# A change to a kernel

A Trainium2 kernel in raw Bass. Each change is traced through the code before it is run; then its result is given, and at the end why.

## The inputs

The reference program's inputs, by name, type and shape:

~~~text
x: float32 [4, 128, 64, 64]
L0_conv_g_w: float32 [64, 128]
L0_conv_g_b: float32 [64]
L0_conv_theta_w: float32 [64, 128]
L0_conv_theta_b: float32 [64]
L0_conv_phi_w: float32 [64, 128]
L0_conv_phi_b: float32 [64]
L0_conv_W_w: float32 [128, 64]
L0_conv_W_b: float32 [128]
L1_conv_Wq: float32 [128, 128]
L1_conv_bq: float32 [128]
L1_conv_Wk: float32 [128, 128]
L1_conv_bk: float32 [128]
L1_conv_Wv: float32 [128, 128]
L1_conv_bv: float32 [128]
~~~

## The kernel

This version passes the check below. Parts that the changes do not touch are left out, as marked.

~~~python
from contextlib import ExitStack
import concourse.bass as bass
from concourse import mybir
ALU = mybir.AluOpType
ACT = mybir.ActivationFunctionType
AX = mybir.AxisListType
F32 = mybir.dt.float32
F32R = mybir.dt.float32r
P = 128
QB = 512
KT = 128
TPG = 2
GC = TPG * QB
SUB = QB // P
HI_BUFS, LO_BUFS = 4, 2
LAG = 2
PIECES_AT = [2 if s in (9, 11) else 1 if s < 14 else 0 for s in range(16)]
TURN_PIECES_AT = [1] * 12 + [2, 2, 0, 0]
TAKE_AT = 2
DEN_AT = 4
RDEN_AT = 6
OUT_AT = 8
FINISH_AT = (9, 7)
PHI_AT, G_AT = 1, 8
K_AT, V_AT = 10, 12
NEXT_Q_AT = 14
DIAG_AT = 14
ROW_AT = 15
POOL_ADDS = (2, 4, 6, 8, 10, 12)
POOL_SPLITS = (3, 5, 8, 10, 13)
class Step:
    def __init__(self, layer, b, i, i_known, prev, nxt, more, blocks, pieces_per_block, turn_pieces):
        self.layer, self.b, self.i, self.prev, self.nxt = layer, b, i, prev, nxt
        self.parity = i_known % 2
        self.g = b * (2 * blocks) + layer * blocks + i
        self.nth = b * blocks + i
        per_image = 2 * blocks * pieces_per_block + turn_pieces
        self.turn = nxt == 1 and layer == 0
        at_turn = b * per_image + blocks * pieces_per_block
        if self.turn:
            self.pieces = at_turn
        elif nxt == layer:
            self.pieces = b * per_image + layer * (blocks * pieces_per_block + turn_pieces) + (i + 1) * pieces_per_block
        else:
            self.pieces = (b + 1) * per_image
        self.next_q = None
        if i_known < blocks - 2:
            self.next_q = (layer, b, i + 2)
        elif more and layer == 1:
            self.next_q = (0, b + 1, i_known + 2 - blocks)
        elif i_known == blocks - 2 and layer == 0:
            self.next_q = (1, b, 0)
        self.kv = layer == 0 and i_known > 0
        self.phi_g = layer == 1 and more
def build(nc, x, wT_theta, b_theta, wT_phi, b_phi, wT_g, b_g, wT_out, b_out,
          wT_q, b_q, w_k, b_k, wT_v, b_v, ident, out):
    B, C, N = x.shape
    IC = wT_theta.shape[1]
    assert C == P and 2 * IC == P and N % (2 * QB) == 0
    BLOCKS = N // QB
    TILES = N // KT
    GROUPS = TILES // TPG
    PIECES = SUB * (N // GC)
    TURN_PIECES = SUB
    PER_IMAGE = 2 * BLOCKS * PIECES + TURN_PIECES
    assert GROUPS == len(PIECES_AT) and sum(PIECES_AT) == PIECES == sum(TURN_PIECES_AT)
    assert BLOCKS == 8 and LAG == 2 and POOL_ADDS[0] > 0 and POOL_ADDS[-1] < GROUPS - 2
    VSTEP = 2 * IC + 2
    TPC = QB // KT
    SCALES = (1.0, float(C) ** -0.5)
    DVE_ADDS = [s for s in range(GROUPS) if s not in POOL_ADDS]
    DVE_SPLITS = [s for s in range(GROUPS) if s not in POOL_SPLITS]
    CONSTS = 19
    KEY_PAIRS = N // GC
    pieces = [(t, kk * GC, GC, kk) for kk in range(KEY_PAIRS) for t in range(SUB)]
    turn_pieces = pieces[:-SUB] + [(t, N - GC, QB, KEY_PAIRS - 1) for t in range(SUB)]
    last_pieces = [(t, N - QB, QB, KEY_PAIRS) for t in range(SUB)]
    with ExitStack() as ctx:
        def sb(name, shape, dt=F32):
            return ctx.enter_context(nc.sbuf_tensor(name, shape, dt))
        def sem(name):
            return ctx.enter_context(nc.semaphore(name))
        mid = nc.dram_tensor("mid", [B, C, N], F32, kind="Internal").ap()
        scores = ctx.enter_context(nc.psum_tensor("scores", [P, 2, GC], F32))
        rough = ctx.enter_context(nc.psum_tensor("rough", [P, GC], F32))
        acc_out = ctx.enter_context(nc.psum_tensor("acc_out", [P, 2, QB], F32))
# ... lines 87 to 92 left out
        mid_new = sb("mid_new", [P, 2, QB])
        x_kv = sb("x_kv", [P, QB])
        x_q = sb("x_q", [P, QB])
        x_res = sb("x_res", [P, QB])
        q_stage = sb("q_stage", [P, QB], F32R)
        q_whole = sb("q_whole", [P, QB])
        qry_a = sb("qry_a", [P, 2, QB], F32R)
        qry_b = sb("qry_b", [P, 2, QB], F32R)
        whole = sb("whole", [P, 2, QB])
        probs = sb("probs", [P, 2, GC])
        probs_hi = sb("probs_hi", [P, HI_BUFS, GC], F32R)
        probs_lo = sb("probs_lo", [P, LO_BUFS, GC], F32R)
        diag = sb("diag", [P, 2, QB], F32R)
        piece_max = sb("piece_max", [P, SUB, KEY_PAIRS + 1])
        query_max = sb("query_max", [P, SUB])
        sums = sb("sums", [P, 2, GC])
        sums_pool = sb("sums_pool", [P, GC])
# ... lines 110 to 116 left out
        wt_phi = sb("wt_phi", [P, P])
        wt_g = sb("wt_g", [P, IC])
# ... lines 119 to 121 left out
        wt_v = sb("wt_v", [P, C])
# ... lines 123 to 128 left out
        TH_B, PHI_B, OUT_B, Q_B, K_B, V_B, K_S = (vec[:, i:i + 1] for i in range(7))
        g_bias = sb("g_bias", [P, 2])
        def first_image(c):
            place = probs if c < BLOCKS // 2 else sums
            return place[:].rearrange("p a (h c) -> p (a h) c", c=QB)[:, c % (BLOCKS // 2)]
# ... lines 134 to 139 left out
        s_xkv = sem("s_xkv")
        s_xq = sem("s_xq")
        s_xres = sem("s_xres")
        p_q, h_q, l_q = sem("p_q"), sem("h_q"), sem("l_q")
        p_phi, h_phi, l_phi = sem("p_phi"), sem("h_phi"), sem("l_phi")
        p_g, h_g, l_g = sem("p_g"), sem("h_g"), sem("l_g")
        h_k, l_k = sem("h_k"), sem("l_k")
        p_v, h_v, l_v = sem("p_v"), sem("h_v"), sem("l_v")
        s_q_hi = sem("s_q_hi")
        s_settled = {nc.gpsimd: sem("s_settled_pool"), nc.sync: sem("s_settled_sp")}
        s_rough = sem("s_rough")
        s_reduced = sem("s_reduced")
        s_qmax = sem("s_qmax")
# ... lines 153 to 170 left out
        s_done = sem("s_done")
        s_mid = sem("s_mid")
        s_stored = sem("s_stored")
        def cols(t, i, n=QB):
            return t[:, bass.ds(i * n, n)] if not isinstance(i, int) else t[:, i * n:(i + 1) * n]
        def image(t, b):
            return t[b] if isinstance(b, int) else t[bass.ds(b, 1)].rearrange("a c n -> (a c) n")
        def settle(eng):
            eng.sem_inc(s_settled[eng], 1)
        def rd(ap):
            return ap.bitcast(F32)
        def g_part(c, lo):
            at = cols(g_vals, c, TPC * VSTEP).rearrange("p (t c) -> p t c", c=VSTEP)
            return at[:, :, IC + 1:2 * IC + 1] if lo else at[:, :, 0:IC]
# ... lines 185 to 190 left out
        def run_layer(eng, b, layer, prev, more, block):
            def step(i, i_known):
                nxt = layer if i_known < BLOCKS - 1 else (1 if layer == 0 else 0 if more else None)
                st = Step(layer, b, i, i_known, layer if i_known else prev, nxt, more,
                          BLOCKS, PIECES, TURN_PIECES)
                block(st)
            step(0, 0)
            with eng.Fori(0, 2) as j:
# ... lines 199 to 202 left out
        def run_all(eng, turn, block):
            run_layer(eng, 0, 0, None, True, block)
            with eng.Fori(0, B - 1) as b:
                turn(b)
                run_layer(eng, b, 1, None, True, block)
                run_layer(eng, b + 1, 0, 1, True, block)
            turn(B - 1)
            run_layer(eng, B - 1, 1, None, False, block)
# ... lines 211 to 220 left out
        def before(st):
            nth = st.nth - 1
            return st.prev, st.g - 1, nth, 1 - st.parity
        def end_of_layer0(b):
            return 0, b * (2 * BLOCKS) + BLOCKS - 1, b * BLOCKS + BLOCKS - 1, 1
        block = ctx.enter_context(nc.Block())
        @block.sync
        def _(sp):
            for h, place in enumerate((probs, sums)):
# ... lines 230 to 252 left out
            def store_mid(b, i, parity):
                settle(sp)
                sp.dma_start(cols(image(mid, b), i), mid_new[:, parity]).then_inc(s_mid, 16)
            def store_out(b, i):
                settle(sp)
                sp.dma_start(cols(image(out, b), i), result[:]).then_inc(s_stored, 16)
            def block_program(st):
                if st.phi_g:
                    sp.wait_ge(p_phi, (st.b + 1) * BLOCKS + st.i)
                    sp.wait_ge(p_g, (st.b + 1) * BLOCKS + st.i)
                    settle(sp)
                    sp.dma_start(x_kv[:], cols(image(x, st.b + 1), st.i)).then_inc(s_xkv, 16)
                if st.next_q:
                    load_q(st.g + 2, *st.next_q)
                if st.prev is not None:
                    sp.wait_ge(s_done, st.g + 2)
                    if st.prev != st.layer:
                        store_out(st.b - 1, BLOCKS - 1)
                    elif st.prev == 1:
                        store_out(st.b, st.i - 1)
                    else:
                        store_mid(st.b, st.i - 1, 1 - st.parity)
                load_residual(st.g, st.layer, st.b, st.i)
            def turn(b):
                _, g, _, parity = end_of_layer0(b)
                load_q(g + 2, 1, b, 1)
                sp.wait_ge(s_done, g + 3)
                store_mid(b, BLOCKS - 1, parity)
# ... lines 281 to 289 left out
        def _(pe):
            mm = nc.tensor.matmul
            def project(place, w, src, done):
                mm(place, w[:], src, start=True, stop=True).then_inc(done, 1)
            def project_keys(place, w, src, done):
                width = w.shape[1]
                for k in range(TPC):
                    last = mm(place[:, k * width:(k + 1) * width], src[:, k * KT:(k + 1) * KT], w[:],
                              start=True, stop=True)
                last.then_inc(done, 1)
            def next_queries(g, layer, place):
                pe.wait_ge(s_xq, 16 * g + 16)
                project(place, (wt_theta, wt_q)[layer], x_q[:], p_q)
            def rough_piece(layer, piece, place):
                t, k0, width, _ = piece
                keys = (phi_a, k_hi)[layer]
                for c in range(0, width, QB):
                    last = mm(place[:, c:c + QB], q_stage[:, t * P:(t + 1) * P],
                              keys[:, k0 + c:k0 + c + QB], start=True, stop=True)
                last.then_inc(s_rough, 1)
            def shift_row(g, parity):
                pe.wait_ge(s_diag, g + 1)
                pe.wait_ge(s_done, g + 1)
                mm(acc_out[:, parity], ones_r[:], diag[:, parity], start=True, stop=True).then_inc(s_row, 1)
            def score_group(layer, g, parity, s):
                pe.wait_ge(s_probs, (g * GROUPS + s) * 2 + 2)
                qa, qb = qry_a[:, parity], qry_b[:, parity]
                for h in range(TPG):
                    k = slice((s * TPG + h) * KT, (s * TPG + h + 1) * KT)
                    place = scores[:, s % 2, h * QB:(h + 1) * QB]
                    if layer == 0:
                        mm(place, phi_a[:, k], qa, start=True, stop=False)
                        last = mm(place, phi_b[:, k], qb, start=False, stop=True)
                    else:
                        mm(place, k_hi[:, k], qa, start=True, stop=False)
                        mm(place, k_lo[:, k], qa, start=False, stop=False)
                        mm(place, k_hi[:, k], qb, start=False, stop=False)
                        last = mm(place, ones_r[:], diag[:, parity], start=False, stop=True)
                last.then_inc(s_scores, 1)
            def value_group(layer, b, g, nth, parity, s):
                if s == 0:
                    pe.wait_ge(s_done, g + 1)
                wait_split(pe, layer, b, nth, s)
                for h in range(TPG):
                    tile = s * TPG + h
                    hi = probs_hi[:, s % HI_BUFS, h * QB:(h + 1) * QB]
                    lo = probs_lo[:, s % LO_BUFS, h * QB:(h + 1) * QB]
                    o = acc_out[:, parity]
                    mm(o, values(layer, tile, False), hi, start=tile == 0, stop=False)
                    mm(o, values(layer, tile, True), hi, start=False, stop=False)
                    last = mm(o, values(layer, tile, False), lo, start=False, stop=tile == TILES - 1)
                last.then_inc(s_used, 1)
# ... lines 342 to 363 left out
            for c in range(BLOCKS):
# ... lines 365 to 369 left out
                if c == 1:
                    pe.wait_ge(h_q, 1)
                if c % TPG == TPG - 1:
                    for t in range(SUB):
                        m = c // TPG * SUB + t
                        pe.wait_ge(s_reduced, max(m, 1))
                        if t == 0:
                            pe.wait_ge(l_phi, c + 2)
                        place = acc_out[:].rearrange("p h c -> p (h c)") if m % 2 else rough[:]
                        rough_piece(0, pieces[m], place)
            shift_row(0, 0)
            pe.wait_ge(s_reduced, PIECES + 1)
            next_queries(1, 0, rough[:, 0:QB])
            pe.wait_ge(s_ones, 4)
            pe.wait_ge(h_g, BLOCKS)
            pe.wait_ge(l_g, BLOCKS + 1)
            def block_program(st):
                run = turn_pieces if st.turn else pieces
                at = TURN_PIECES_AT if st.turn else PIECES_AT
                m = 0
                def piece():
                    nonlocal m
                    if m == 0:
                        pe.wait_ge(h_q, st.g + 2)
                    if st.turn and run[m][0] == 0:
                        pe.wait_ge(h_k, st.b * BLOCKS + (run[m][1] + run[m][2]) // QB)
                    if st.phi_g and st.nxt == 0 and run[m][0] == 0:
                        pe.wait_ge(l_phi, (st.b + 1) * BLOCKS + (run[m][1] + run[m][2]) // QB + 1)
                    if st.phi_g and s == PHI_AT + 1:
                        pe.wait_ge(h_phi, (st.b + 1) * BLOCKS + st.i + 1)
                    if st.phi_g and s == G_AT + 1:
                        pe.wait_ge(h_g, (st.b + 1) * BLOCKS + st.i + 1)
                    if st.kv and s == V_AT + 1:
                        pe.wait_ge(h_v, st.nth)
                    pe.wait_ge(s_reduced, st.pieces + m + 1)
                    rough_piece(st.nxt, run[m], rough[:])
                    m += 1
                for s in range(GROUPS):
                    if s == ROW_AT and st.nxt == 0:
                        shift_row(st.g + 1, 1 - st.parity)
                    if s == 0:
                        pe.wait_ge(l_q, st.g + 1)
                        if st.layer == 0 and st.prev == 1:
                            pe.wait_ge(l_g, (st.b + 1) * BLOCKS + 1)
                        if st.layer == 0:
                            pe.wait_ge(s_row_sb, st.nth + 1)
                        else:
                            pe.wait_ge(s_diag, st.g + 1)
                    score_group(st.layer, st.g, st.parity, s)
                    if st.nxt is not None and at[s]:
                        piece()
                    if st.prev is not None:
                        layer, g, nth, parity = before(st)
                        if s == DEN_AT:
# ... lines 424 to 430 left out
                    elif st.prev is not None:
                        b = st.b if st.prev == st.layer else st.b - 1
                        value_group(st.prev, b, st.g - 1, st.nth - 1, 1 - st.parity, GROUPS + s - LAG)
                    if st.nxt is not None and at[s] == 2:
                        piece()
                    if s in (PHI_AT, G_AT) and st.phi_g:
                        n = (st.b + 1) * BLOCKS + st.i
                        pe.wait_ge(s_reduced, st.pieces + m + 1)
                        if s == PHI_AT:
                            pe.wait_ge(s_xkv, 16 * (n - BLOCKS) + 16)
                            project(rough[:, 0:QB], wt_phi, x_kv[:], p_phi)
                        else:
                            project_keys(rough[:, QB:GC], wt_g, x_kv[:], p_g)
                    if s == V_AT and st.kv:
                        pe.wait_ge(s_reduced, st.pieces + m + 1)
                        pe.wait_ge(s_done, st.g + 2)
                        project_keys(rough[:, QB:GC], wt_v, mid_new[:, 1 - st.parity], p_v)
                    if s == NEXT_Q_AT and st.next_q:
                        pe.wait_ge(s_reduced, st.pieces + PIECES + 1)
                        next_queries(st.g + 2, st.next_q[0], rough[:, 0:QB])
                if st.nxt is None or st.turn:
                    for s in range(GROUPS - LAG, GROUPS):
                        value_group(st.layer, st.b, st.g, st.nth, st.parity, s)
# ... lines 454 to 457 left out
            def turn(b):
                _, g, nth, parity = end_of_layer0(b)
                pe.wait_ge(s_done, g + 3)
                pe.wait_ge(h_k, nth + 1)
                pe.wait_ge(s_reduced, b * PER_IMAGE + (BLOCKS + 1) * PIECES + 1)
                banks = (rough[:, 0:QB], rough[:, QB:GC], acc_out[:, 0], acc_out[:, 1])
                for t, piece in enumerate(last_pieces):
                    rough_piece(1, piece, banks[t])
                pe.wait_ge(s_probs, (g + 1) * (2 * GROUPS) + 4)
                next_queries(g + 2, 1, scores[:, 0, 0:QB])
                project_keys(scores[:, 1, 0:QB], wt_v, mid_new[:, parity], p_v)
                pe.wait_ge(h_q, g + 3)
                pe.wait_ge(h_v, nth + 1)
                pe.wait_ge(l_k, nth + 2)
                pe.wait_ge(l_v, nth + 2)
            run_all(pe, turn, block_program)
        @block.scalar
        def _(act):
            def copy(dst, src, bias=None, scale=1.0):
                if bias is None:
                    return nc.scalar.activation(dst, src, ACT.Copy)
                return nc.scalar.activation(dst, src, ACT.Identity, bias=bias, scale=scale)
            def take_q(g, layer, src, first=False):
                act.wait_ge(p_q, g + 1)
                if not first:
                    act.wait_ge(l_q, g)
                bias = (TH_B, Q_B)[layer]
                copy(q_whole[:], src, bias)
                copy(q_stage[:], src, bias).then_inc(h_q, 1)
            def take_phi(n, c, src):
                act.wait_ge(p_phi, n + 1)
                act.wait_ge(l_phi, n + 1)
                copy(whole[0:IC, 0], src[0:IC], PHI_B[0:IC])
                copy(cols(phi_b, c)[IC:P], src[IC:P], PHI_B[IC:P])
                copy(cols(phi_a, c), src, PHI_B).then_inc(h_phi, 1)
            def take_g(n, c, src):
                act.wait_ge(p_g, n + 1)
                act.wait_ge(l_g, n + 1)
                src = src[:, 0:TPC * IC]
                copy(whole[:, 1, 0:TPC * IC], src)
                copy(g_part(c, False), src.rearrange("p (t c) -> p t c", c=IC)).then_inc(h_g, 1)
            def make_k(n, c, src):
                act.wait_ge(l_k, n + 1)
                copy(cols(k_hi, c), src, K_B, K_S)
                copy(whole[:, 0], src, K_B, K_S).then_inc(h_k, 1)
            def take_v(n, c, src):
                act.wait_ge(p_v, n + 1)
                act.wait_ge(l_v, n + 1)
                copy(whole[:, 1], src)
                copy(cols(v_vals, c), src).then_inc(h_v, 1)
            def shift_to_row(g, nth, parity):
                act.wait_ge(s_row, nth + 1)
                act.wait_ge(l_q, g + 1)
                copy(qry_b[0:IC, parity], acc_out[0:IC, parity]).then_inc(s_row_sb, 1)
            def take_output(layer, g, parity):
                act.wait_ge(s_used, (g + 1) * GROUPS + HI_BUFS)
                act.wait_ge(s_done, g + 2)
                if layer == 0:
                    copy(y_sb[0:IC + 1], acc_out[0:IC + 1, parity]).then_inc(s_y, 1)
                else:
                    copy(o_sb[:], acc_out[:, parity]).then_inc(s_y, 1)
            def exponentials(layer, prev, b, g, nth, s):
                n = g * GROUPS + s
                act.wait_ge(s_scores, n + 1)
                if s < 2:
                    act.wait_ge(s_split, splits_before(layer, b, nth) + s - 1)
                else:
                    wait_split(act, layer, b, nth, s - 2)
                last, blocks = (s - 2) % GROUPS, nth + (1 if s >= 2 else 0)
                if layer == 1 and last in POOL_ADDS:
                    act.wait_ge(s_plus, blocks * len(POOL_ADDS) + POOL_ADDS.index(last) + 1)
                elif layer == 1 or (s < 2 and prev == 1):
                    act.wait_ge(s_added, blocks * len(DVE_ADDS) + DVE_ADDS.index(last) + 1)
                nc.scalar.activation(probs[:, s % 2], scores[:, s % 2], ACT.Exp,
                                     scale=SCALES[layer]).then_inc(s_probs, 1)
                act.wait_ge(s_used, n + 1)
                nc.scalar.activation(probs_hi[:, s % HI_BUFS], scores[:, s % 2], ACT.Exp,
                                     scale=SCALES[layer]).then_inc(s_probs, 1)
            act.wait_ge(s_const, 16 * CONSTS)
            act.wait_ge(s_vec, 2)
            take_q(0, 0, rough[:, 0:QB], first=True)
            for c in range(BLOCKS):
                take_phi(c, c, scores[:, c % 2, 0:QB])
                take_g(c, c, scores[:, c % 2, QB:GC])
            shift_to_row(0, 0, 0)
            take_q(1, 0, rough[:, 0:QB])
            def block_program(st):
                for s in range(GROUPS):
                    if s == ROW_AT and st.nxt == 0:
                        shift_to_row(st.g + 1, st.nth + 1, 1 - st.parity)
                    if s == TAKE_AT and st.prev is not None:
                        layer, g, _, parity = before(st)
                        take_output(layer, g, parity)
                    exponentials(st.layer, st.prev, st.b, st.g, st.nth, s)
                    if st.phi_g:
                        n = (st.b + 1) * BLOCKS + st.i
                        if s == PHI_AT:
                            act.wait_ge(l_k, (st.b + 1) * BLOCKS + 1)
                            take_phi(n, st.i, rough[:, 0:QB])
                        if s == G_AT:
                            act.wait_ge(l_v, (st.b + 1) * BLOCKS + 1)
                            take_g(n, st.i, rough[:, QB:GC])
                    if st.kv:
                        n, c = st.nth - 1, st.i - 1
                        if s == K_AT:
                            act.wait_ge(s_done, st.g + 2)
                            act.wait_ge(l_phi, (st.b + 1) * BLOCKS + 1)
                            act.wait_ge(l_g, (st.b + 1) * BLOCKS + 1)
                            make_k(n, c, mid_new[:, 1 - st.parity])
                        if s == V_AT:
                            take_v(n, c, rough[:, QB:GC])
                    if s == NEXT_Q_AT and st.next_q:
                        take_q(st.g + 2, st.next_q[0], rough[:, 0:QB])
                if st.nxt is None or st.turn:
                    take_output(st.layer, st.g, st.parity)
            def turn(b):
                _, g, nth, parity = end_of_layer0(b)
                act.wait_ge(s_done, g + 3)
                make_k(nth, BLOCKS - 1, mid_new[:, parity])
                take_q(g + 2, 1, scores[:, 0, 0:QB])
                take_v(nth, BLOCKS - 1, scores[:, 1, 0:QB])
            run_all(act, turn, block_program)
        @block.vector
        def _(dve):
            def reduce_piece(n, piece, src):
                t, _, width, place = piece
                dve.wait_ge(s_rough, n + 1)
                nc.vector.reduce_max(piece_max[:, t, place:place + 1], src[:, 0:width], AX.X).then_inc(s_reduced, 1)
            def shift(g, parity, count, places):
                dve.wait_ge(s_reduced, count + 1)
                nc.vector.reduce_max(query_max[:], piece_max[:, :, 0:places], AX.X).then_inc(s_qmax, 1)
                dve.wait_ge(s_qmax, g + 1)
                nc.vector.tensor_tensor(
                    diag[:, parity].rearrange("p (t c) -> p t c", c=P),
                    neg_ident[:].unsqueeze(1).to_broadcast([P, SUB, P]),
                    query_max[:].unsqueeze(2).to_broadcast([P, SUB, P]), ALU.mult).then_inc(s_diag, 1)
            def split(layer, g, s):
                if layer == 0 and s in POOL_SPLITS:
                    return
                n = g * GROUPS + s
                dve.wait_ge(s_probs, 2 * n + 6)
                dve.wait_ge(s_used, n + 3)
                nc.vector.tensor_tensor(probs_lo[:, s % LO_BUFS], probs[:, s % 2], rd(probs_hi[:, s % HI_BUFS]),
                                        ALU.subtract).then_inc(s_split, 1)
            def add(nth, parity, s):
                if s not in DVE_ADDS:
                    return
                k = DVE_ADDS.index(s)
                if k == 0:
                    nc.vector.tensor_copy(sums[:, parity], probs[:, s % 2]).then_inc(s_added, 1)
                    return
                dve.wait_ge(s_added, (nth + 1) * len(DVE_ADDS) + k)
                nc.vector.tensor_tensor(sums[:, parity], sums[:, parity], probs[:, s % 2],
                                        ALU.add).then_inc(s_added, 1)
# ... lines 612 to 627 left out
            def finish(layer, g, nth, parity):
                dve.wait_ge(s_xres, 16 * g + 16)
                if layer == 0:
                    dve.wait_ge(s_wy, nth + 1)
                    dve.wait_ge(s_mid, 16 * nth + 16)
                    src, dst, bias = acc_out[:, parity], mid_new[:, parity], OUT_B
                else:
                    dve.wait_ge(s_norm, g + 1)
                    src, dst, bias = result[:], result[:], V_B
                nc.vector.scalar_tensor_tensor(out=dst, in0=src, scalar=bias, in1=x_res[:],
                                               op0=ALU.add, op1=ALU.add).then_inc(s_done, 1)
# ... lines 639 to 653 left out
            dve.wait_ge(s_small, 1)
            nc.vector.tensor_copy(K_S, rough[:, 0:1]).then_inc(s_vec, 1)
            nc.vector.tensor_tensor(OUT_B, rough[:, QB:QB + 1], vec[:, 7:8], ALU.add).then_inc(s_vec, 1)
            dve.wait_ge(s_vec, 2)
            for m, piece in enumerate(pieces):
                reduce_piece(m, piece, acc_out[:].rearrange("p h c -> p (h c)") if m % 2 else rough[:])
            shift(0, 0, PIECES, KEY_PAIRS)
            def block_program(st):
                run = turn_pieces if st.turn else pieces
                at = TURN_PIECES_AT if st.turn else PIECES_AT
                m = 0
                for s in range(GROUPS):
                    if st.prev is not None:
                        layer, g, nth, parity = before(st)
                        if s == DEN_AT + 1:
                            reciprocals(g, parity)
                        if s == RDEN_AT + 1:
                            normalise(layer, g, nth, parity)
                        if s == FINISH_AT[layer]:
                            finish(layer, g, nth, parity)
                    if s == DIAG_AT and st.nxt is not None and not st.turn:
                        shift(st.g + 1, 1 - st.parity, st.pieces + PIECES, KEY_PAIRS)
                    if st.nxt is not None and at[s]:
                        reduce_piece(st.pieces + m, run[m], rough[:])
                        m += 1
                    if s > 0:
                        split(st.layer, st.g, s - 1)
                        if st.layer == 1:
                            add(st.nth, st.parity, s - 1)
                    elif st.prev is not None:
                        layer, g, nth, parity = before(st)
                        split(layer, g, GROUPS - 1)
                        if layer == 1:
                            add(nth, parity, GROUPS - 1)
                    if st.nxt is not None and at[s] == 2:
                        reduce_piece(st.pieces + m, run[m], rough[:])
                        m += 1
                if st.nxt is None or st.turn:
                    split(st.layer, st.g, GROUPS - 1)
                    if st.layer == 1:
                        add(st.nth, st.parity, GROUPS - 1)
                    reciprocals(st.g, st.parity)
                    normalise(st.layer, st.g, st.nth, st.parity)
                    finish(st.layer, st.g, st.nth, st.parity)
            def turn(b):
                _, g, _, parity = end_of_layer0(b)
                banks = (rough[:, 0:QB], rough[:, QB:GC], acc_out[:, 0], acc_out[:, 1])
                done = b * PER_IMAGE + (BLOCKS + 1) * PIECES
                for t, piece in enumerate(last_pieces):
                    reduce_piece(done + t, piece, banks[t])
                shift(g + 1, 1 - parity, done + TURN_PIECES, KEY_PAIRS + 1)
            run_all(dve, turn, block_program)
        @block.gpsimd
        def _(pool):
            def lo_part(dst, w, hi, done):
                nc.gpsimd.tensor_tensor(dst, w, rd(hi), ALU.subtract).then_inc(done, 1)
            def split_q(g, parity, first=False):
                pool.wait_ge(h_q, g + 1)
                if not first:
                    pool.wait_ge(s_probs, (g - 1) * (2 * GROUPS) + 4)
                    settle(pool)
                nc.gpsimd.tensor_copy(qry_a[:, parity], rd(q_stage[:])).then_inc(s_q_hi, 1)
                lo_part(qry_b[:, parity], q_whole[:], q_stage[:], l_q)
            def split_phi(n, c):
                pool.wait_ge(h_phi, n + 1)
                at = cols(phi_a, c)[0:IC]
                lo_part(at, whole[0:IC, 0], at, l_phi)
# ... lines 721 to 730 left out
            def split(g, s):
                n = g * GROUPS + s
                pool.wait_ge(s_probs, 2 * n + 6)
                pool.wait_ge(s_used, n + 3)
                nc.gpsimd.tensor_tensor(probs_lo[:, s % LO_BUFS], probs[:, s % 2], rd(probs_hi[:, s % HI_BUFS]),
                                        ALU.subtract).then_inc(s_split_pool, 1)
# ... lines 737 to 746 left out
            def add(g, nth, s):
                k = POOL_ADDS.index(s)
                pool.wait_ge(s_probs, (g * GROUPS + s) * 2 + 5)
                if k == 0:
                    settle(pool)
                    nc.gpsimd.tensor_copy(sums_pool[:], probs[:, s % 2]).then_inc(s_plus, 1)
                    return
                pool.wait_ge(s_plus, (nth + 1) * len(POOL_ADDS) + k)
                nc.gpsimd.tensor_tensor(sums_pool[:], sums_pool[:], probs[:, s % 2],
                                        ALU.add).then_inc(s_plus, 1)
# ... lines 757 to 765 left out
            def block_program(st):
                if st.nxt is not None:
                    split_q(st.g + 1, 1 - st.parity)
                if st.prev == 1:
                    _, g, nth, parity = before(st)
                    fold(g, nth, parity)
                for s in range(GROUPS):
                    if s in POOL_ADDS and st.layer == 1:
                        add(st.g, st.nth, s)
                    if s in POOL_SPLITS and st.layer == 0:
                        split(st.g, s)
                    if st.kv:
                        if s == K_AT:
                            split_k(st.nth - 1, st.i - 1)
                        if s == V_AT + 1:
                            split_v(st.nth - 1, st.i - 1)
                    if s == PHI_AT + 1 and st.phi_g:
                        split_phi((st.b + 1) * BLOCKS + st.i, st.i)
                    if s == G_AT and st.phi_g:
                        split_g((st.b + 1) * BLOCKS + st.i, st.i)
                if st.nxt is None:
                    fold(st.g, st.nth, st.parity)
            def turn(b):
                _, _, nth, _ = end_of_layer0(b)
                split_k(nth, BLOCKS - 1)
                split_v(nth, BLOCKS - 1)
            run_all(pool, turn, block_program)
def kernel(x, L0_conv_g_w, L0_conv_g_b, L0_conv_theta_w, L0_conv_theta_b, L0_conv_phi_w, L0_conv_phi_b,
# ... lines 794 to 797 left out
    def turned(w):
        return np.ascontiguousarray(np.asarray(w).T)
    def column(v):
        return np.asarray(v).reshape(-1, 1)
# ... lines 802 to 814 left out
    args = {n: nc.dram_tensor(n, a.shape, mybir.dt.from_np(a.dtype), kind="ExternalInput").ap()
            for n, a in arrays.items()}
    out = nc.dram_tensor("out", arrays["x"].shape, F32, kind="ExternalOutput").ap()
# ... lines 818 to 821 left out
~~~

## The check

Each version is built for the chip and then run in the instruction-level simulator with its race detector on. The run must end, and the outputs must be finite and agree with the reference within bounds. A version can fail by a data race, a semaphore race, a deadlock, NaN or inf, wrong values, a read of memory that it has not written, or a refusal by the build. The simulator fills memory that was never written with NaN and refuses most reads of bytes that still belong to an earlier tile.

## Change 1, to the kernel above

~~~diff
--- before.py
+++ after.py
@@ -14,35 +14,28 @@
 SUB = QB // P
 HI_BUFS, LO_BUFS = 4, 2
 LAG = 2
-PIECES_AT = [2 if s in (9, 11) else 1 if s < 14 else 0 for s in range(16)]
-TURN_PIECES_AT = [1] * 12 + [2, 2, 0, 0]
+PIECES_AT = [3 if s in (6, 8, 10, 12) else 2 if s < 14 else 0 for s in range(16)]
+TURN_PIECES_AT = [2] * 14 + [0, 0]
 TAKE_AT = 2
 DEN_AT = 4
 RDEN_AT = 6
 OUT_AT = 8
 FINISH_AT = (9, 7)
-PHI_AT, G_AT = 1, 8
-K_AT, V_AT = 10, 12
-NEXT_Q_AT = 14
+PHI_AT, G_AT = 8, 10
+K_AT, V_AT = 10, 10
+NEXT_Q_AT = 12
 DIAG_AT = 14
 ROW_AT = 15
-POOL_ADDS = (2, 4, 6, 8, 10, 12)
-POOL_SPLITS = (3, 5, 8, 10, 13)
+POOL_ADDS = (2, 4, 5, 7, 8, 9, 11, 13)
+POOL_SPLITS = (5, 7, 9, 11)
 class Step:
-    def __init__(self, layer, b, i, i_known, prev, nxt, more, blocks, pieces_per_block, turn_pieces):
+    def __init__(self, layer, b, i, i_known, prev, nxt, more, blocks, pieces_per_block):
         self.layer, self.b, self.i, self.prev, self.nxt = layer, b, i, prev, nxt
         self.parity = i_known % 2
         self.g = b * (2 * blocks) + layer * blocks + i
         self.nth = b * blocks + i
-        per_image = 2 * blocks * pieces_per_block + turn_pieces
         self.turn = nxt == 1 and layer == 0
-        at_turn = b * per_image + blocks * pieces_per_block
-        if self.turn:
-            self.pieces = at_turn
-        elif nxt == layer:
-            self.pieces = b * per_image + layer * (blocks * pieces_per_block + turn_pieces) + (i + 1) * pieces_per_block
-        else:
-            self.pieces = (b + 1) * per_image
+        self.pieces = (self.g + 1) * pieces_per_block
         self.next_q = None
         if i_known < blocks - 2:
             self.next_q = (layer, b, i + 2)
@@ -60,10 +53,8 @@
     BLOCKS = N // QB
     TILES = N // KT
     GROUPS = TILES // TPG
-    PIECES = SUB * (N // GC)
-    TURN_PIECES = SUB
-    PER_IMAGE = 2 * BLOCKS * PIECES + TURN_PIECES
-    assert GROUPS == len(PIECES_AT) and sum(PIECES_AT) == PIECES == sum(TURN_PIECES_AT)
+    PIECES = SUB * BLOCKS
+    assert GROUPS == len(PIECES_AT) and sum(PIECES_AT) == PIECES == sum(TURN_PIECES_AT) + SUB
     assert BLOCKS == 8 and LAG == 2 and POOL_ADDS[0] > 0 and POOL_ADDS[-1] < GROUPS - 2
     VSTEP = 2 * IC + 2
     TPC = QB // KT
@@ -71,10 +62,8 @@
     DVE_ADDS = [s for s in range(GROUPS) if s not in POOL_ADDS]
     DVE_SPLITS = [s for s in range(GROUPS) if s not in POOL_SPLITS]
     CONSTS = 19
-    KEY_PAIRS = N // GC
-    pieces = [(t, kk * GC, GC, kk) for kk in range(KEY_PAIRS) for t in range(SUB)]
-    turn_pieces = pieces[:-SUB] + [(t, N - GC, QB, KEY_PAIRS - 1) for t in range(SUB)]
-    last_pieces = [(t, N - QB, QB, KEY_PAIRS) for t in range(SUB)]
+    pieces = [(t, c) for c in range(BLOCKS) for t in range(SUB)]
+    last_pieces = pieces[-SUB:]
     with ExitStack() as ctx:
         def sb(name, shape, dt=F32):
             return ctx.enter_context(nc.sbuf_tensor(name, shape, dt))
@@ -94,7 +83,7 @@
         x_kv = sb("x_kv", [P, QB])
         x_q = sb("x_q", [P, QB])
         x_res = sb("x_res", [P, QB])
-        q_stage = sb("q_stage", [P, QB], F32R)
+        q_stage = sb("q_stage", [P, 2, QB], F32R)
         q_whole = sb("q_whole", [P, QB])
         qry_a = sb("qry_a", [P, 2, QB], F32R)
         qry_b = sb("qry_b", [P, 2, QB], F32R)
@@ -103,7 +92,7 @@
         probs_hi = sb("probs_hi", [P, HI_BUFS, GC], F32R)
         probs_lo = sb("probs_lo", [P, LO_BUFS, GC], F32R)
         diag = sb("diag", [P, 2, QB], F32R)
-        piece_max = sb("piece_max", [P, SUB, KEY_PAIRS + 1])
+        piece_max = sb("piece_max", [P, SUB, BLOCKS])
         query_max = sb("query_max", [P, SUB])
         sums = sb("sums", [P, 2, GC])
         sums_pool = sb("sums_pool", [P, GC])
@@ -192,7 +181,7 @@
             def step(i, i_known):
                 nxt = layer if i_known < BLOCKS - 1 else (1 if layer == 0 else 0 if more else None)
                 st = Step(layer, b, i, i_known, layer if i_known else prev, nxt, more,
-                          BLOCKS, PIECES, TURN_PIECES)
+                          BLOCKS, PIECES)
                 block(st)
             step(0, 0)
             with eng.Fori(0, 2) as j:
@@ -223,6 +212,9 @@
             return st.prev, st.g - 1, nth, 1 - st.parity
         def end_of_layer0(b):
             return 0, b * (2 * BLOCKS) + BLOCKS - 1, b * BLOCKS + BLOCKS - 1, 1
+        def two_banks(m):
+            return cols(rough, m % 2)
+        four_banks = (rough[:, 0:QB], rough[:, QB:GC], acc_out[:, 0], acc_out[:, 1])
         block = ctx.enter_context(nc.Block())
         @block.sync
         def _(sp):
@@ -300,13 +292,10 @@
             def next_queries(g, layer, place):
                 pe.wait_ge(s_xq, 16 * g + 16)
                 project(place, (wt_theta, wt_q)[layer], x_q[:], p_q)
-            def rough_piece(layer, piece, place):
-                t, k0, width, _ = piece
+            def rough_piece(layer, parity, piece, place):
+                t, c = piece
                 keys = (phi_a, k_hi)[layer]
-                for c in range(0, width, QB):
-                    last = mm(place[:, c:c + QB], q_stage[:, t * P:(t + 1) * P],
-                              keys[:, k0 + c:k0 + c + QB], start=True, stop=True)
-                last.then_inc(s_rough, 1)
+                mm(place, q_stage[:, parity, t * P:(t + 1) * P], cols(keys, c), start=True, stop=True).then_inc(s_rough, 1)
             def shift_row(g, parity):
                 pe.wait_ge(s_diag, g + 1)
                 pe.wait_ge(s_done, g + 1)
@@ -370,13 +359,11 @@
                 if c == 1:
                     pe.wait_ge(h_q, 1)
                 if c % TPG == TPG - 1:
-                    for t in range(SUB):
-                        m = c // TPG * SUB + t
-                        pe.wait_ge(s_reduced, max(m, 1))
-                        if t == 0:
-                            pe.wait_ge(l_phi, c + 2)
-                        place = acc_out[:].rearrange("p h c -> p (h c)") if m % 2 else rough[:]
-                        rough_piece(0, pieces[m], place)
+                    pe.wait_ge(l_phi, c + 2)
+                    for m in range((c - 1) * SUB, (c + 1) * SUB):
+                        if m >= SUB:
+                            pe.wait_ge(s_reduced, m - SUB + 2)
+                        rough_piece(0, 0, pieces[m], four_banks[m % SUB])
             shift_row(0, 0)
             pe.wait_ge(s_reduced, PIECES + 1)
             next_queries(1, 0, rough[:, 0:QB])
@@ -384,28 +371,27 @@
             pe.wait_ge(h_g, BLOCKS)
             pe.wait_ge(l_g, BLOCKS + 1)
             def block_program(st):
-                run = turn_pieces if st.turn else pieces
                 at = TURN_PIECES_AT if st.turn else PIECES_AT
+                free_bank = acc_out[:, 1 - st.parity]
                 m = 0
                 def piece():
                     nonlocal m
+                    t, c = pieces[m]
                     if m == 0:
                         pe.wait_ge(h_q, st.g + 2)
-                    if st.turn and run[m][0] == 0:
-                        pe.wait_ge(h_k, st.b * BLOCKS + (run[m][1] + run[m][2]) // QB)
-                    if st.phi_g and st.nxt == 0 and run[m][0] == 0:
-                        pe.wait_ge(l_phi, (st.b + 1) * BLOCKS + (run[m][1] + run[m][2]) // QB + 1)
-                    if st.phi_g and s == PHI_AT + 1:
-                        pe.wait_ge(h_phi, (st.b + 1) * BLOCKS + st.i + 1)
-                    if st.phi_g and s == G_AT + 1:
-                        pe.wait_ge(h_g, (st.b + 1) * BLOCKS + st.i + 1)
-                    if st.kv and s == V_AT + 1:
-                        pe.wait_ge(h_v, st.nth)
-                    pe.wait_ge(s_reduced, st.pieces + m + 1)
-                    rough_piece(st.nxt, run[m], rough[:])
+                    if t == 0 and st.turn:
+                        pe.wait_ge(h_k, st.b * BLOCKS + c + 1)
+                    if t == 0 and st.layer == 1 and st.nxt == 0:
+                        pe.wait_ge(l_phi, (st.b + 1) * BLOCKS + c + 2)
+                    pe.wait_ge(s_reduced, st.pieces + m)
+                    rough_piece(st.nxt, 1 - st.parity, pieces[m], two_banks(m))
                     m += 1
                 for s in range(GROUPS):
                     if s == ROW_AT and st.nxt == 0:
+                        if st.next_q:
+                            pe.wait_ge(h_q, st.g + 3)
+                        elif st.kv:
+                            pe.wait_ge(h_v, st.nth)
                         shift_row(st.g + 1, 1 - st.parity)
                     if s == 0:
                         pe.wait_ge(l_q, st.g + 1)
@@ -416,8 +402,9 @@
                         else:
                             pe.wait_ge(s_diag, st.g + 1)
                     score_group(st.layer, st.g, st.parity, s)
-                    if st.nxt is not None and at[s]:
-                        piece()
+                    if st.nxt is not None:
+                        for _ in range(min(at[s], 2)):
+                            piece()
                     if st.prev is not None:
                         layer, g, nth, parity = before(st)
                         if s == DEN_AT:
@@ -431,23 +418,26 @@
                     elif st.prev is not None:
                         b = st.b if st.prev == st.layer else st.b - 1
                         value_group(st.prev, b, st.g - 1, st.nth - 1, 1 - st.parity, GROUPS + s - LAG)
-                    if st.nxt is not None and at[s] == 2:
+                    if st.nxt is not None and at[s] == 3:
                         piece()
-                    if s in (PHI_AT, G_AT) and st.phi_g:
+                    if s == PHI_AT and st.phi_g:
                         n = (st.b + 1) * BLOCKS + st.i
-                        pe.wait_ge(s_reduced, st.pieces + m + 1)
-                        if s == PHI_AT:
-                            pe.wait_ge(s_xkv, 16 * (n - BLOCKS) + 16)
-                            project(rough[:, 0:QB], wt_phi, x_kv[:], p_phi)
-                        else:
-                            project_keys(rough[:, QB:GC], wt_g, x_kv[:], p_g)
+                        pe.wait_ge(s_xkv, 16 * (n - BLOCKS) + 16)
+                        pe.wait_ge(s_done, st.g + 2)
+                        project(free_bank, wt_phi, x_kv[:], p_phi)
+                    if s == G_AT and st.phi_g:
+                        pe.wait_ge(h_phi, (st.b + 1) * BLOCKS + st.i + 1)
+                        project_keys(free_bank, wt_g, x_kv[:], p_g)
                     if s == V_AT and st.kv:
-                        pe.wait_ge(s_reduced, st.pieces + m + 1)
                         pe.wait_ge(s_done, st.g + 2)
-                        project_keys(rough[:, QB:GC], wt_v, mid_new[:, 1 - st.parity], p_v)
+                        project_keys(free_bank, wt_v, mid_new[:, 1 - st.parity], p_v)
                     if s == NEXT_Q_AT and st.next_q:
-                        pe.wait_ge(s_reduced, st.pieces + PIECES + 1)
-                        next_queries(st.g + 2, st.next_q[0], rough[:, 0:QB])
+                        pe.wait_ge(s_done, st.g + 2)
+                        if st.kv:
+                            pe.wait_ge(h_v, st.nth)
+                        if st.phi_g:
+                            pe.wait_ge(h_g, (st.b + 1) * BLOCKS + st.i + 1)
+                        next_queries(st.g + 2, st.next_q[0], free_bank)
                 if st.nxt is None or st.turn:
                     for s in range(GROUPS - LAG, GROUPS):
                         value_group(st.layer, st.b, st.g, st.nth, st.parity, s)
@@ -459,10 +449,9 @@
                 _, g, nth, parity = end_of_layer0(b)
                 pe.wait_ge(s_done, g + 3)
                 pe.wait_ge(h_k, nth + 1)
-                pe.wait_ge(s_reduced, b * PER_IMAGE + (BLOCKS + 1) * PIECES + 1)
-                banks = (rough[:, 0:QB], rough[:, QB:GC], acc_out[:, 0], acc_out[:, 1])
+                pe.wait_ge(s_reduced, (g + 2) * PIECES - SUB + 1)
                 for t, piece in enumerate(last_pieces):
-                    rough_piece(1, piece, banks[t])
+                    rough_piece(1, 1 - parity, piece, four_banks[t])
                 pe.wait_ge(s_probs, (g + 1) * (2 * GROUPS) + 4)
                 next_queries(g + 2, 1, scores[:, 0, 0:QB])
                 project_keys(scores[:, 1, 0:QB], wt_v, mid_new[:, parity], p_v)
@@ -477,13 +466,13 @@
                 if bias is None:
                     return nc.scalar.activation(dst, src, ACT.Copy)
                 return nc.scalar.activation(dst, src, ACT.Identity, bias=bias, scale=scale)
-            def take_q(g, layer, src, first=False):
+            def take_q(g, layer, parity, src, first=False):
                 act.wait_ge(p_q, g + 1)
                 if not first:
                     act.wait_ge(l_q, g)
                 bias = (TH_B, Q_B)[layer]
                 copy(q_whole[:], src, bias)
-                copy(q_stage[:], src, bias).then_inc(h_q, 1)
+                copy(q_stage[:, parity], src, bias).then_inc(h_q, 1)
             def take_phi(n, c, src):
                 act.wait_ge(p_phi, n + 1)
                 act.wait_ge(l_phi, n + 1)
@@ -535,13 +524,14 @@
                                      scale=SCALES[layer]).then_inc(s_probs, 1)
             act.wait_ge(s_const, 16 * CONSTS)
             act.wait_ge(s_vec, 2)
-            take_q(0, 0, rough[:, 0:QB], first=True)
+            take_q(0, 0, 0, rough[:, 0:QB], first=True)
             for c in range(BLOCKS):
                 take_phi(c, c, scores[:, c % 2, 0:QB])
                 take_g(c, c, scores[:, c % 2, QB:GC])
             shift_to_row(0, 0, 0)
-            take_q(1, 0, rough[:, 0:QB])
+            take_q(1, 0, 1, rough[:, 0:QB])
             def block_program(st):
+                free_bank = acc_out[:, 1 - st.parity]
                 for s in range(GROUPS):
                     if s == ROW_AT and st.nxt == 0:
                         shift_to_row(st.g + 1, st.nth + 1, 1 - st.parity)
@@ -551,12 +541,12 @@
                     exponentials(st.layer, st.prev, st.b, st.g, st.nth, s)
                     if st.phi_g:
                         n = (st.b + 1) * BLOCKS + st.i
-                        if s == PHI_AT:
+                        if s == PHI_AT + 1:
                             act.wait_ge(l_k, (st.b + 1) * BLOCKS + 1)
-                            take_phi(n, st.i, rough[:, 0:QB])
-                        if s == G_AT:
+                            take_phi(n, st.i, free_bank)
+                        if s == G_AT + 1:
                             act.wait_ge(l_v, (st.b + 1) * BLOCKS + 1)
-                            take_g(n, st.i, rough[:, QB:GC])
+                            take_g(n, st.i, free_bank)
                     if st.kv:
                         n, c = st.nth - 1, st.i - 1
                         if s == K_AT:
@@ -564,28 +554,28 @@
                             act.wait_ge(l_phi, (st.b + 1) * BLOCKS + 1)
                             act.wait_ge(l_g, (st.b + 1) * BLOCKS + 1)
                             make_k(n, c, mid_new[:, 1 - st.parity])
-                        if s == V_AT:
-                            take_v(n, c, rough[:, QB:GC])
-                    if s == NEXT_Q_AT and st.next_q:
-                        take_q(st.g + 2, st.next_q[0], rough[:, 0:QB])
+                        if s == V_AT + 1:
+                            take_v(n, c, free_bank)
+                    if s == NEXT_Q_AT + 1 and st.next_q:
+                        take_q(st.g + 2, st.next_q[0], st.parity, free_bank)
                 if st.nxt is None or st.turn:
                     take_output(st.layer, st.g, st.parity)
             def turn(b):
                 _, g, nth, parity = end_of_layer0(b)
                 act.wait_ge(s_done, g + 3)
                 make_k(nth, BLOCKS - 1, mid_new[:, parity])
-                take_q(g + 2, 1, scores[:, 0, 0:QB])
+                take_q(g + 2, 1, parity, scores[:, 0, 0:QB])
                 take_v(nth, BLOCKS - 1, scores[:, 1, 0:QB])
             run_all(act, turn, block_program)
         @block.vector
         def _(dve):
             def reduce_piece(n, piece, src):
-                t, _, width, place = piece
+                t, c = piece
                 dve.wait_ge(s_rough, n + 1)
-                nc.vector.reduce_max(piece_max[:, t, place:place + 1], src[:, 0:width], AX.X).then_inc(s_reduced, 1)
-            def shift(g, parity, count, places):
-                dve.wait_ge(s_reduced, count + 1)
-                nc.vector.reduce_max(query_max[:], piece_max[:, :, 0:places], AX.X).then_inc(s_qmax, 1)
+                nc.vector.reduce_max(piece_max[:, t, c:c + 1], src, AX.X).then_inc(s_reduced, 1)
+            def shift(g, parity):
+                dve.wait_ge(s_reduced, (g + 1) * PIECES + 1)
+                nc.vector.reduce_max(query_max[:], piece_max[:], AX.X).then_inc(s_qmax, 1)
                 dve.wait_ge(s_qmax, g + 1)
                 nc.vector.tensor_tensor(
                     diag[:, parity].rearrange("p (t c) -> p t c", c=P),
@@ -656,10 +646,9 @@
             nc.vector.tensor_tensor(OUT_B, rough[:, QB:QB + 1], vec[:, 7:8], ALU.add).then_inc(s_vec, 1)
             dve.wait_ge(s_vec, 2)
             for m, piece in enumerate(pieces):
-                reduce_piece(m, piece, acc_out[:].rearrange("p h c -> p (h c)") if m % 2 else rough[:])
-            shift(0, 0, PIECES, KEY_PAIRS)
+                reduce_piece(m, piece, four_banks[m % SUB])
+            shift(0, 0)
             def block_program(st):
-                run = turn_pieces if st.turn else pieces
                 at = TURN_PIECES_AT if st.turn else PIECES_AT
                 m = 0
                 for s in range(GROUPS):
@@ -672,10 +661,11 @@
                         if s == FINISH_AT[layer]:
                             finish(layer, g, nth, parity)
                     if s == DIAG_AT and st.nxt is not None and not st.turn:
-                        shift(st.g + 1, 1 - st.parity, st.pieces + PIECES, KEY_PAIRS)
-                    if st.nxt is not None and at[s]:
-                        reduce_piece(st.pieces + m, run[m], rough[:])
-                        m += 1
+                        shift(st.g + 1, 1 - st.parity)
+                    if st.nxt is not None:
+                        for _ in range(min(at[s], 2)):
+                            reduce_piece(st.pieces + m, pieces[m], two_banks(m))
+                            m += 1
                     if s > 0:
                         split(st.layer, st.g, s - 1)
                         if st.layer == 1:
@@ -685,8 +675,8 @@
                         split(layer, g, GROUPS - 1)
                         if layer == 1:
                             add(nth, parity, GROUPS - 1)
-                    if st.nxt is not None and at[s] == 2:
-                        reduce_piece(st.pieces + m, run[m], rough[:])
+                    if st.nxt is not None and at[s] == 3:
+                        reduce_piece(st.pieces + m, pieces[m], two_banks(m))
                         m += 1
                 if st.nxt is None or st.turn:
                     split(st.layer, st.g, GROUPS - 1)
@@ -697,11 +687,9 @@
                     finish(st.layer, st.g, st.nth, st.parity)
             def turn(b):
                 _, g, _, parity = end_of_layer0(b)
-                banks = (rough[:, 0:QB], rough[:, QB:GC], acc_out[:, 0], acc_out[:, 1])
-                done = b * PER_IMAGE + (BLOCKS + 1) * PIECES
                 for t, piece in enumerate(last_pieces):
-                    reduce_piece(done + t, piece, banks[t])
-                shift(g + 1, 1 - parity, done + TURN_PIECES, KEY_PAIRS + 1)
+                    reduce_piece((g + 2) * PIECES - SUB + t, piece, four_banks[t])
+                shift(g + 1, 1 - parity)
             run_all(dve, turn, block_program)
         @block.gpsimd
         def _(pool):
@@ -712,8 +700,8 @@
                 if not first:
                     pool.wait_ge(s_probs, (g - 1) * (2 * GROUPS) + 4)
                     settle(pool)
-                nc.gpsimd.tensor_copy(qry_a[:, parity], rd(q_stage[:])).then_inc(s_q_hi, 1)
-                lo_part(qry_b[:, parity], q_whole[:], q_stage[:], l_q)
+                nc.gpsimd.tensor_copy(qry_a[:, parity], rd(q_stage[:, parity])).then_inc(s_q_hi, 1)
+                lo_part(qry_b[:, parity], q_whole[:], q_stage[:, parity], l_q)
             def split_phi(n, c):
                 pool.wait_ge(h_phi, n + 1)
                 at = cols(phi_a, c)[0:IC]
~~~

### Trace

1. The diff, in order.
- Constants: PIECES_AT, TURN_PIECES_AT, PHI_AT/G_AT 8/10, V_AT 10, NEXT_Q_AT 12, POOL_ADDS (8 entries), POOL_SPLITS (4 entries).
- Step: `self.pieces = (self.g + 1) * pieces_per_block`. PIECES is 32, and a piece is (t, c), one 512-column bank.
- SBUF: q_stage gains a parity dimension (+2 KiB); piece_max has 8 places.
- PSUM: two_banks(m) is rough's half m % 2; four_banks adds both halves of acc_out.
- PE: prologue pieces, in-block pieces, and projections moved from rough to `free_bank = acc_out[:, 1 - st.parity]`; new waits on s_done, h_phi, h_g, h_v, h_q.
- ACT: take_phi, take_g, take_v and take_q come one step after their projection and read free_bank.
- DVE: reduce and shift counts. Pool: split_q reads q_stage by parity.

2. Counts. PIECES_AT is 3 at 6, 8, 10, 12 (12 pieces) and 2 at ten other steps (20), total 32 = 4 * 8. The turn has 14 * 2 = 28 = 32 - 4. POOL_ADDS ends at 13 < 14. All three asserts hold.

3. Is each rough bank free when a piece overwrites it? `shift` waits `(g + 1) * PIECES + 1`, so s_reduced starts one ahead. Piece m reuses the bank of m - 2, whose reduce brings the count to st.pieces + m - 2 + 2 = st.pieces + m, exactly the wait. For m = 0 the previous user is piece 30 of the block before, or t = 0 of the turn's last_pieces; both are counted by then. s_rough rises once per piece and reduce waits n + 1, with 32 pieces per block (28 + 4 at the turn), so numbering is continuous. The turn waits (g+2)*32 - 3, which means 28 pieces of that block reduced.

4. Prologue. At c = 1 pieces 0..7 run on four banks; m = 4 waits 2 (piece 0 reduced), m = 31 waits 29 (piece 27). The removed `max(m, 1)` leaves m = 0..3 with no s_reduced wait. Could DVE still be reading K_S or OUT_B from rough? ACT waits `s_vec, 2` before take_q, and PE waits `h_q, 1` before these pieces, so those reads are finished. `l_phi, c + 2` covers both chunks c - 1 and c. shift_row(0, 0) waits s_diag, which follows every reduce. next_queries(1) then waits 33, and block 0's first piece waits h_q 2, so ACT has read rough bank 0.

5. When is free_bank free? finish(k) gives s_done = k + 3, as the store's wait `st.g + 2` for block g - 1 shows. The previous block's values go into that bank at s = 0 and 1, take_output reads it at 2, and finish comes at 7 (layer 1) or 9 (layer 0). Each of phi, v and next_queries waits `s_done, st.g + 2`. The g projection follows phi and its h_phi wait. denominators, reciprocal_rows and out_projection are left out; their steps 4, 6 and 8 precede those finishes.

6. Reuse inside one block. Layer 1: phi at PE 8, read at ACT 9, `h_phi` before g at 10; g read at ACT 11, `h_g` before queries at 12; queries read at ACT 13. Layer 0: v at 10, read at ACT 11, `h_v, st.nth` before queries; take_v for n = nth - 1 makes h_v = nth. After that, shift_row at 15 waits `h_q, st.g + 3`; every block with nxt = 0 has a next_q (i = 6 included). With nxt = 1 in layer 1, the next block's piece 0 waits h_q for the same value before value_group overwrites the bank at s = 2.

7. Turn block, i = 7: no next_q, so is take_v's read of acc_out[:, 0] ordered before last_pieces t = 2? PE waits `h_k, nth + 1`, which ACT increments in its turn after take_v. The Trainium skill says the ScalarE queue is strict FIFO; this kernel already signals q_whole through the following copy's h_q. PE's tail values also depend on later exponentials. acc_out[:, 1] is covered by `s_done, g + 3`. Block 0 of layer 1 writes these banks only after its s_diag wait. This orders the reuse.

8. q_stage. Block g runs pieces on [1 - parity] (query g + 1), and take_q(g + 2) writes [parity], last holding query g. Query g's rough pieces ran in block g - 1 and precede the p_q matmul on PE; split_q(g) is covered by the `l_q` wait. Parities: i = 6 takes layer 1's query 0 into 0; the turn takes query 1 into 1; last_pieces read 0. Layer 1's i = 6, 7 take the next image's 0, 1. Consistent.

9. Are the keys ready? At the turn, chunk 6 starts with m = 24 at step 12 and waits h_k b*8+7; make_k runs at ACT step 10 after finish at 9. In layer 1's i = 7, cumulative pieces are 12 before step 6, 15, 17, 20, 22, 25, 27 after step 11, so m = 28 falls at step 12. It waits l_phi (b+1)*8+9, given by Pool's split_phi at step 9. Chunk 7 is therefore present.

10. Deadlock by the new placements. PE at 8 waits for finish, done by DVE at 7 after pieces of steps 0..6. PE at 10 has issued score 10 before its h_phi wait; ACT reaches take_phi after exponentials 9, needing split 7 (DVE step 8) and Pool add 7. PE at 12 waits h_g, after exponentials 11, whose scores and split 9 are already fed. The third piece in a step waits for the step's first reduce, which DVE does before its split. Does Pool jam? At 9 it adds before split_phi; at 10 split_g waits h_g from ACT 11, and exponentials 11 need only add 9, already done. Add 11 is first needed by exponentials 13. Layer 0: Pool split(11) precedes split_v, and ACT reaches take_v after exponentials 11. Shift at DVE 14 follows all pieces, and shift_row comes at PE 15. No cycle appears.

11. Adds and splits. DVE_ADDS becomes 0, 1, 3, 6, 10, 12, 14, 15; steps 14 and 15 stay on DVE as exponentials with s < 2 require. The waits use len and index, so they follow the tuples. wait_split, splits_before and fold are left out, as are the initial increments.

12. Operands. Each piece matmul fits one bank of 512 fp32; project_keys writes 4 * 64 or 4 * 128 columns into one bank, without open accumulation there. The accumulating group uses the other acc_out bank, so its bits survive. piece_max's 32 places are all written before shift, counting last_pieces. SBUF grows about 2 KiB; the omitted allocations prevent a sum.

13. No fault follows from the printed lines. The riskiest new access is free_bank's chain of writers; `pe.wait_ge(s_done, st.g + 2)` opens it and `pe.wait_ge(h_q, st.g + 3)` or the next piece 0's h_q wait closes it. The remaining risk lies in unseen counters and the turn's implicit take_v ordering. The forecast is a pass.

Verdict before the run: it passes the check (chance of passing: 82 in 100).

### Result

The version passed the check.

## Why change 1 passed

A near version failed with a data race:

~~~text
RaceCondition: Single-core race (core 0)
WRITE(q_stage) without proper synchronization with prior op READ(q_stage) which is PE instruction #231, but this WRITE is only synchronized with PE instructions through #230.
Prior Instruction I-1032 :  PE Matmult wait:S[s_reduced]>=62 out=[dt.float32@rough_set:[[1024, 128], [1, 512]]] in=[dt.float32r@phi_a_set+3584:[[4096, 128], [1, 512]], dt.float32r@q_stage_set+256:[[512, 128], [1, 128]]] start_tensor_calc=True stop_tensor_calc=True tile_size=(128, 128) tile_position=(0, 0)  update:S[s_rough]++1
[cut]
~~~

From that version to this one (the hunks that bear on the fault; 5 others are left out):

~~~diff
--- before.py
+++ after.py
@@ -84,5 +84,5 @@
         x_q = sb("x_q", [P, QB])
         x_res = sb("x_res", [P, QB])
-        q_stage = sb("q_stage", [P, QB], F32R)
+        q_stage = sb("q_stage", [P, 2, QB], F32R)
         q_whole = sb("q_whole", [P, QB])
         qry_a = sb("qry_a", [P, 2, QB], F32R)
@@ -293,8 +293,8 @@
                 pe.wait_ge(s_xq, 16 * g + 16)
                 project(place, (wt_theta, wt_q)[layer], x_q[:], p_q)
-            def rough_piece(layer, piece, place):
+            def rough_piece(layer, parity, piece, place):
                 t, c = piece
                 keys = (phi_a, k_hi)[layer]
-                mm(place, q_stage[:, t * P:(t + 1) * P], cols(keys, c), start=True, stop=True).then_inc(s_rough, 1)
+                mm(place, q_stage[:, parity, t * P:(t + 1) * P], cols(keys, c), start=True, stop=True).then_inc(s_rough, 1)
             def shift_row(g, parity):
                 pe.wait_ge(s_diag, g + 1)
@@ -385,5 +385,5 @@
                         pe.wait_ge(l_phi, (st.b + 1) * BLOCKS + c + 2)
                     pe.wait_ge(s_reduced, st.pieces + m)
-                    rough_piece(st.nxt, pieces[m], two_banks(m))
+                    rough_piece(st.nxt, 1 - st.parity, pieces[m], two_banks(m))
                     m += 1
                 for s in range(GROUPS):
@@ -467,5 +467,5 @@
                     return nc.scalar.activation(dst, src, ACT.Copy)
                 return nc.scalar.activation(dst, src, ACT.Identity, bias=bias, scale=scale)
-            def take_q(g, layer, src, first=False):
+            def take_q(g, layer, parity, src, first=False):
                 act.wait_ge(p_q, g + 1)
                 if not first:
@@ -473,5 +473,5 @@
                 bias = (TH_B, Q_B)[layer]
                 copy(q_whole[:], src, bias)
-                copy(q_stage[:], src, bias).then_inc(h_q, 1)
+                copy(q_stage[:, parity], src, bias).then_inc(h_q, 1)
             def take_phi(n, c, src):
                 act.wait_ge(p_phi, n + 1)
@@ -558,5 +558,5 @@
                             take_v(n, c, free_bank)
                     if s == NEXT_Q_AT + 1 and st.next_q:
-                        take_q(st.g + 2, st.next_q[0], free_bank)
+                        take_q(st.g + 2, st.next_q[0], st.parity, free_bank)
                 if st.nxt is None or st.turn:
                     take_output(st.layer, st.g, st.parity)
~~~

The easiest place to break is `q_stage`. `next_queries` is now issued at step 12, and `take_q` follows at ACT step 13. PE still issues pieces 30 and 31 of the same block at step 13, reading the query before that one.

In the near version both used one buffer. The message's read waits `s_reduced>=62`, which is 32 + 30, so it is piece 30 of block 0. Its offsets agree: +256 is t = 2 and +3584 is chunk 7. `take_q` for query 2 waits `p_q` from step 12 and comes after `exponentials` 13, which waits for scores 13. PE issues those scores just before piece 30, so #230 is likely their last matmul. Nothing made ACT wait for #231.

Here the pieces read `q_stage[:, parity, t * P:(t + 1) * P]` with `1 - st.parity`, while `copy(q_stage[:, parity], src, bias).then_inc(h_q, 1)` gets `st.parity`. PE last read that half in block g - 1, before the matmul that raises `p_q`; the Trainium skill's TensorE page says matmuls complete in program order. `act.wait_ge(l_q, g)` covers Pool's reads.

The old kernel needed one buffer only: `next_queries` sat at 14, after every piece, behind `pe.wait_ge(s_reduced, st.pieces + PIECES + 1)`. The rule, that a write must be ordered after the earlier read, comes from the message.

The trace in hindsight. The forecast was right. Step 8 decided it: block g reads half `1 - parity` and `take_q` writes half `parity`, the very difference from the near version. Step 13 ranked the `free_bank` chain as riskiest; the near run shows `q_stage` was the closer danger, though step 8 had already closed it.

Steps 5 and 11 leaned on left-out bodies (`denominators`, `reciprocal_rows`, `out_projection`, `fold`, `wait_split`, `splits_before`), and steps 4 and 9 on the unseen initial `l_phi` count. The pass settles those doubts, and step 7's implicit ordering of `take_v`, for the simulator only. A chip was not run.

To carry over. When a projection and the copy that takes its result move earlier in a block, list the matmuls still to be issued that read the copy's destination; the copy needs a wait behind them or a second half of the buffer.
